# A change to a kernel

A Trainium2 kernel in raw Bass. Each change is traced through the code before it is run; then its result is given, and at the end why.

## The inputs

From the reference program:

~~~python
kernel_name = 'mk_xattn_ffn_d1_seqx_r4_061e3f'
~~~

The reference program's inputs, by name, type and shape:

~~~text
x: float32 [16, 100, 512]
ctx_2048: float32 [16, 361, 512]
itok_BxS_0_1023: int32 [16, 100]
L0_xattn_W_kvc: float32 [512, 128]
L0_xattn_W_dq: float32 [512, 192]
L0_xattn_W_uq: float32 [192, 2048]
L0_xattn_W_qr: float32 [192, 1024]
L0_xattn_W_uk: float32 [128, 2048]
L0_xattn_W_kr: float32 [128, 64]
L0_xattn_W_uv: float32 [128, 2048]
L0_xattn_W_o: float32 [2048, 512]
L0_ffn_gate_w: float32 [1408, 512]
L0_ffn_up_w: float32 [1408, 512]
L0_ffn_down_w: float32 [512, 1408]
L0_ffn_gate_s: float32 [1408]
L0_ffn_up_s: float32 [1408]
L0_ffn_down_s: float32 [512]
~~~

## The kernel

This version passes the check below. Parts that the changes do not touch are left out, as marked.

~~~python
from contextlib import ExitStack
import numpy as np
import concourse.bass as bass
from concourse import mybir
F32 = mybir.dt.float32
F32R = mybir.dt.float32r
I32 = mybir.dt.int32
BF16 = mybir.dt.bfloat16
ALU = mybir.AluOpType
ACT = mybir.ActivationFunctionType
AX = mybir.AxisListType
P = 128
NB, LQ, LK, D = 16, 100, 361, 512
H, HD, R = 16, 128, 64
KVC, QC = 128, 192
LOOKBACK = 8
WIN = LOOKBACK + 1
# ... lines 18 to 21 left out
KC = D // P
TOK = NB * LQ
GQ = 7
GK = GQ * WIN
HALF = P // 2
GR = P
GROUPS = 3
GSTART = (0, 13, 26)
STEP = 40
STEPS = 8
TB = STEP * STEPS
BLOCKS = TOK // TB
BG = STEPS * GROUPS
ALLG = BLOCKS * BG
PERIOD = 5
HH = H // 2
SR = GQ * HH
SK = 2 * SR
LT = 80
NLT = TB // LT
ROW = KVC + R
KT = 3
# ... lines 44 to 55 stand in the diff
    def __call__(self, b, k):
        return b * self.per + k
def build(nc, a):
    with ExitStack() as whole:
        def sb(name, shape, dt=F32, stack=whole):
# ... lines 61 to 67 stand in the diff
        rows = sb("rows", [LT, NLT, D])
        with ExitStack() as plain:
            rowsT32 = sb("rowsT32", [P, KC, TB], F32, plain)
# ... lines 71 to 73 left out
        ln_q = NormStage("lnq", sb, sem, rows, rowsT32, None, ps, ident)
        ln_f = NormStage("lnf", sb, sem, rows, rowsT, four, ps, ident)
# ... lines 76 to 80 left out
        qc_mm = sem("qc_mm")
        ffn = {}
        with ExitStack() as places:
# ... lines 84 to 91 left out
                ffn["raw"] = sb("ffn_raw", [P, IC, WR], F32, plain)
            ffn["lo"] = sb("ffn_lo", [P, IC, WR], F32R, places)
            ffn["hi_front"] = sb("hi_front", [P, FRONT, WR], F32R, places)
            ffn["unread"] = sb("unread", [P, WR], F32, places)
        w = {}
        for name, shape, dt in (
            ("wvo_hi", [P, H, D], F32R), ("wvo_lo", [P, H, D], F32R),
            ("wl_hi", [P, H, P], F32R), ("wl_lo", [P, H, P], F32R), ("wl_2", [P, H, P], F32R),
            ("wr_hi", [P, H, R], F32R), ("wr_lo", [P, H, R], F32R), ("wr_2", [P, H, R], F32R),
# ... lines 101 to 107 stand in the diff
        build_setup(nc, a, w, ps, ident, table, rows, rowsT32, four32, ln_q, qc_mm)
        with ExitStack() as ctx:
            with nc.Block() as block:
                shared = build_attention(nc, block, ctx, a, w, ffn, ps, ident, table, x1, rows, rowsT32, four,
                                         ln_q, ln_f, sums, qc_mm)
                build_ffn(nc, block, ctx, a, ffn, ps, ident, x1, rows, rowsT, four, ln_f, sums, scale, shared,
                          low_mass, low_any, low_flag)
def compress(pe, b, m, w, rowsT, ps, ln, qc_mm):
    pe.wait_ge(ln.hi_ok, Count(NLT)(b, NLT))
    for c in range(KC):
        last = pe.matmul(ps[:, m, 0:TB], w["wdq"][:, c, m * P:(m + 1) * P], rowsT[:, c, :],
                         start=(c == 0), stop=(c == KC - 1))
    last.then_inc(qc_mm, 1)
def build_setup(nc, a, w, ps, ident, table, rows, rowsT, four, ln, qc_mm):
    with ExitStack() as ctx:
        def sb(name, shape, dt=F32, stack=ctx):
            return stack.enter_context(nc.sbuf_tensor(name, shape, dt))
        def sem(name):
            return ctx.enter_context(nc.semaphore(name))
        RAWS = 4
        UQ, UK, UV, QR, WO = 0, 2 * P, 3 * P, 4 * P, 5 * P
        HW = WO + D
        with ExitStack() as plain:
            raw = [sb(f"ctx_raw{i}", [P, KC, TROWS], F32, plain) for i in range(RAWS)]
        lo = [sb(f"ctx_lo{i}", [P, KC, TROWS], F32R) for i in range(RAWS)]
# ... lines 133 to 145 stand in the diff
        part = [sb(f"tab_part{i}", [P, KT, ROW]) for i in range(2)]
        tab = [sb(f"tab{i}", [P, KT, ROW]) for i in range(2)]
        segh = sb("segh", [P, ALLG], I32)
# ... lines 149 to 155 stand in the diff
        sink = sb("sink", [P, KT, R])
        wkv_raw = four[:, :, 0:ROW]
        wkvcT = four[:, :, ROW:ROW + P]
        wkr = sb("wkr", [P, R])
        wkv = sb("wkv", [P, KC, 2 * ROW], F32R)
        hw = [sb(f"head_w{i}", [P, HW]) for i in range(2)]
        w_in, kr_in, seg_in, rk_in, const_in, mask_in = (
            sem(s) for s in ("w_in", "kr_in", "seg_in", "rk_in", "const_in", "mask_in"))
        ctx_in = [sem(f"ctx_in{i}") for i in range(RAWS)]
        hw_in = [sem(f"head_in{i}") for i in range(2)]
        fold, fold_ev, wkv_hi, wkv_lo = (sem(s) for s in ("fold", "fold_ev", "wkv_hi", "wkv_lo"))
        pad, sums, mean, ctx_hi, ctx_lo = (sem(s) for s in ("pad", "sums", "mean", "ctx_hi", "ctx_lo"))
        mm, part_ev, tab_sum, rope_c, rope_s, tab_done = (
            sem(s) for s in ("mm", "part_ev", "tab_sum", "rope_c", "rope_s", "tab_done"))
# ... lines 170 to 176 stand in the diff
                turn(n, 0, n)
            with eng.Fori(1, NB // 4) as q:
                for i in range(4):
                    turn(4 * q + i, q, i)
        with nc.Block() as block:
            @block.sync
            def _(sp):
                def load_ctx(n, i):
                    sp.dma_start(raw[i][:, :, 0:LK], a["ctxT"][bass.ds(n, 1), :, :, :].rearrange("o p c k -> (o p) c k")
                                 ).then_inc(ctx_in[i], 16)
                def load_head(n, i):
                    sp.dma_start(hw[i][:, :], a["head_w"][bass.ds(n, 1), :, :].rearrange("o p c -> (o p) c")
                                 ).then_inc(hw_in[i], 16)
                sp.dma_start(wkvcT, a["wkvcT"].rearrange("p (c k) -> p c k", c=KC)).then_inc(kr_in, 16)
# ... lines 191 to 197 stand in the diff
                load_ctx(1, 1)
                load_head(0, 0)
                sp.dma_start(rows[:, :, :], a["x"][0:TB, :].rearrange("(t p) d -> p t d", p=LT)).then_inc(x_in, 16)
# ... lines 201 to 213 left out
                    sp.wait_ge(r_lo, 2 * n - 2)
                    load_head(n, n % 2)
                sp.wait_ge(const_in, 80)
# ... lines 217 to 222 stand in the diff
                pool.dma_start(w["mask"][:, :], a["mask"]).then_inc(const_in, 16)
                pool.dma_start(w["cosq"][:, :, :], a["cosq"]).then_inc(const_in, 16)
# ... lines 225 to 231 stand in the diff
                    for hf in range(2):
                        pool.tensor_tensor(rc[:, :, 32 * hf:32 * hf + 32], t[:, :, KVC + 32 * hf:KVC + 32 * hf + 32],
                                           cosk[:, :, :], ALU.mult).then_inc(rope_c, 1)
                        pool.tensor_tensor(rs[:, :, 32 * hf:32 * hf + 32],
                                           t[:, :, KVC + 32 - 32 * hf:KVC + 64 - 32 * hf],
                                           sink[:, :, 32 * hf:32 * hf + 32], ALU.mult).then_inc(rope_s, 1)
                    pool.wait_ge(rope_c, 2 * n + 2)
                    pool.wait_ge(rope_s, 2 * n + 2)
                    pool.tensor_tensor(t[:, :, KVC:ROW], rc[:, :, :], rs[:, :, :], ALU.add).then_inc(tab_done, 1)
                    pool.wait_ge(tab_done, n + 1)
                    pool.dma_start(table_rows[bass.ds(n, 1), :, :, :].rearrange("o p t c -> (o p) t c"),
                                   t[:, :, :]).then_inc(tab_out[i % 2], 16)
                    if isinstance(n, int) and n == 0:
                        ln.root(pool, 0)
# ... lines 246 to 256 stand in the diff
                act.wait_ge(fold_ev, 1)
                act.wait_ge(w_in, 16)
                act.activation(wkv[:, :, 0:ROW], wkv_raw[:, :, :], ACT.Copy).then_inc(wkv_hi, 1)
                def high_context(n, q, i):
                    act.wait_ge(ctx_in[i], 16 * (q + 1))
                    if not isinstance(n, int) or n >= 2:
                        act.wait_ge(mm, n - 1)
                    for c in range(KC):
# ... lines 265 to 274 stand in the diff
                    act.activation(part[i % 2][:, :, :], ps[:, b:b + 3, ROW:2 * ROW], ACT.Copy).then_inc(part_ev, 1)
                    act.wait_ge(l_mm, n + 1)
                    for k, name in enumerate(("wl_hi", "wl_2")):
                        act.activation(w[name][:, bass.ds(n, 1), :].rearrange("p o c -> p (o c)"),
                                       ps[:, 6, k * P:(k + 1) * P], ACT.Copy).then_inc(l_hi, 1)
                    act.wait_ge(v_mm, n + 1)
                    act.activation(w["wvo_hi"][:, bass.ds(n, 1), :].rearrange("p o c -> p (o c)"), ps[:, 7, :],
                                   ACT.Copy).then_inc(v_hi, 1)
                    for k, name in enumerate(("wr_hi", "wr_2")):
                        act.activation(w[name][:, bass.ds(n, 1), :].rearrange("p o c -> p (o c)"),
                                       hw[i % 2][:, QR + k * R:QR + (k + 1) * R], ACT.Copy).then_inc(r_hi, 1)
# ... lines 286 to 292 stand in the diff
                turns(act, turn)
                high_weights(NB - 1, NB - 1)
                for t in range(NLT):
                    ln.high(act, 0, t, (0, 1))
            @block.vector
            def _(dve):
                done = [0]
                def link(ins):
                    done[0] += 1
                    ins.then_inc(chain, 1)
                    dve.wait_ge(chain, done[0])
                def key_mask_work():
                    neg = w["neg_all"][:, :].rearrange("p (g j) -> p g j", j=WIN)
                    link(dve.tensor_copy(seghf[:, :], segh[:, :]))
                    link(dve.tensor_tensor(keyh[:, :, :], seghf[:, :].unsqueeze(2).to_broadcast([P, ALLG, WIN]),
                                           joff9[:, :].unsqueeze(1).to_broadcast([P, ALLG, WIN]), ALU.add))
                    link(dve.tensor_scalar(neg, keyh[:, :, :], 0.0, float(LK - 1), ALU.max, ALU.min))
# ... lines 310 to 327 stand in the diff
                                         blocks32[:, :].unsqueeze(1).to_broadcast([P, GROUPS, GK])))
                    dve.memset(done_mark[:, :], 0.0).then_inc(index_ok, 1)
                dve.wait_ge(wkv_hi, 1)
                dve.tensor_tensor(wkv[:, :, ROW:2 * ROW], wkv_raw[:, :, :], wkv[:, :, 0:ROW].bitcast(F32),
                                  ALU.subtract).then_inc(wkv_lo, 1)
                def low_weights(n, q, i):
# ... lines 334 to 337 left out
                    dve.tensor_tensor(tab[i % 2][:, :, :], ps[:, b:b + 3, 0:ROW], part[i % 2][:, :, :],
                                      ALU.add).then_inc(tab_sum, 1)
                    def at(name, rows=slice(0, P)):
                        return w[name][rows, bass.ds(n, 1), :].rearrange("p o c -> p (o c)")
                    dve.wait_ge(l_hi, 2 * n + 2)
                    dve.tensor_tensor(at("wl_lo"), ps[:, 6, 0:P], at("wl_hi").bitcast(F32),
                                      ALU.subtract).then_inc(l_lo, 1)
                    low = slice(R, P)
                    dve.tensor_tensor(at("wl_2", low), ps[low, 6, P:2 * P], at("wl_2", low).bitcast(F32),
                                      ALU.subtract).then_inc(l_lo, 1)
                    dve.wait_ge(v_hi, n + 1)
                    dve.tensor_tensor(at("wvo_lo"), ps[:, 7, :], at("wvo_hi").bitcast(F32),
                                      ALU.subtract).then_inc(v_lo, 1)
                    dve.wait_ge(r_hi, 2 * n + 2)
                    dve.tensor_tensor(at("wr_lo"), hw[i % 2][:, QR:QR + R], at("wr_hi").bitcast(F32),
                                      ALU.subtract).then_inc(r_lo, 1)
                    dve.tensor_tensor(at("wr_2", low), hw[i % 2][low, QR + R:QR + 2 * R],
# ... lines 355 to 362 stand in the diff
                        index_work()
                    if isinstance(n, int):
                        for piece in ((0, 1, 2, 3), (4,), (5,), (6,))[n]:
                            ln.piece(dve, 0, piece, x_in)
# ... lines 367 to 370 left out
            def _(pe):
# ... lines 372 to 377 left out
                def turn(n, q, i):
                    later = not isinstance(n, int)
                    b = 3 * (i % 2)
                    pe.wait_ge(ctx_hi, n + 1)
# ... lines 382 to 390 left out
                    pe.wait_ge(ctx_lo, n + 1)
# ... lines 392 to 408 left out
                pe.wait_ge(tab_sum, NB - 1)
# ... lines 410 to 413 left out
class NormStage:
    def __init__(self, tag, sb, sem, rows, t_hi, t_lo, ps, ident):
        self.rows, self.t_hi, self.t_lo, self.ps, self.ident = rows, t_hi, t_lo, ps, ident
# ... lines 417 to 421 left out
        self.stats_ok, self.power_ok, self.aggr_ok, self.var_ok, self.rstd_ok, self.norm_ok, self.turned, \
            self.hi_ok, self.lo_ok = (
                sem(f"{tag}_{s}") for s in ("stats", "power", "aggr", "var", "rstd", "norm", "turned", "hi", "lo"))
# ... lines 425 to 428 left out
    def variance(self, dve, b):
# ... lines 430 to 434 left out
        dve.tensor_scalar(self.var[:, :], self.mv[:, :, 1], EPS, None, ALU.add).then_inc(self.var_ok, 1)
# ... lines 436 to 439 left out
    def normalise(self, dve, b, t):
        dve.wait_ge(self.rstd_ok, self.c1(b, 1))
        dve.tensor_scalar(self.rows[:, t, :], self.rows[:, t, :], self.mv[:, t, 0:1],
                          self.rstd[:, t:t + 1], ALU.subtract, ALU.mult).then_inc(self.norm_ok, 1)
# ... lines 444 to 453 left out
    def high(self, act, b, t, banks):
        act.wait_ge(self.turned, self.c4(b, t + 1))
        act.activation(self.t_hi[:, :, t * LT:(t + 1) * LT], self._bank(t, banks), ACT.Copy).then_inc(self.hi_ok, 1)
    def low(self, dve, b, t, banks):
        dve.wait_ge(self.hi_ok, self.c4(b, t + 1))
        cols = slice(t * LT, (t + 1) * LT)
        dve.tensor_tensor(self.t_lo[:, :, cols], self._bank(t, banks), self.t_hi[:, :, cols].bitcast(F32),
                          ALU.subtract).then_inc(self.lo_ok, 1)
    def piece(self, dve, b, n, x_in, loads=1):
        if n == 0:
            dve.wait_ge(x_in, 16 * loads)
# ... lines 465 to 478 left out
class Residual:
    def __init__(self, tag, sem, rows, src, dst):
        self.src, self.dst, self.rows = src, dst, rows
        self.loaded = [sem(f"{tag}_in{i}") for i in range(2)]
        self.summed = sem(f"{tag}_sum")
        self.stored = [sem(f"{tag}_out{i}") for i in range(2)]
    def _tile(self, ap, b, t):
        return ap[bass.ds(b * TB + t * LT, LT), :]
    def load(self, sp, b, t, fresh=False):
# ... lines 488 to 491 left out
    def store(self, sp, b, t):
        sp.wait_ge(self.summed, Count(NLT)(b, t + 1))
        sp.dma_start(self._tile(self.dst, b, t), self.rows[t % 2][:, :]).then_inc(self.stored[t % 2], 16)
    def start(self, sp, b, fresh=False):
# ... lines 496 to 504 left out
    def add(self, dve, b, t, done, bank):
        i = t % 2
        dve.wait_ge(self.loaded[i], b * 32 + 16 * (t // 2) + 16)
        dve.wait_ge(done, Count(NLT)(b, t + 1))
        dve.tensor_tensor(self.rows[i][:, :], bank, self.rows[i][:, :], ALU.add).then_inc(self.summed, 1)
    def finish(self, sp):
        for s in self.stored:
            sp.wait_ge(s, 32 * BLOCKS)
def build_attention(nc, block, ctx, a, w, ffn, ps, ident, table, x1, rows, rowsT, four, ln, ln_f, sums, qc_mm):
    def sb(name, shape, dt=F32, stack=ctx):
        return stack.enter_context(nc.sbuf_tensor(name, shape, dt))
    def sem(name):
        return ctx.enter_context(nc.semaphore(name))
    E = 2 * GROUPS
# ... lines 519 to 524 stand in the diff
    rot = [sb(f"rot{i}", [GR, GROUPS, 2, R]) for i in range(2)]
    rc = sb("rot_c", [GR, GROUPS, R])
    rs = sb("rot_s", [GR, GROUPS, R])
    q_lat = sb("q_lat", [P, 2, TB, HH])
    with ExitStack() as s1:
        pf = [sb(f"prob_wide{i}", [P, E, GK], stack=s1) for i in range(2)]
        pt = [sb(f"probT{i}", [P, GROUPS * SK], stack=s1) for i in range(2)]
    with ExitStack() as s2:
        oT = sb("oT", [P, KC, TB], stack=s2)
    with ExitStack() as s3:
# ... lines 535 to 542 stand in the diff
    sd = [sb(f"score_shift{i}", [P, E, WIN]) for i in range(2)]
    ex = [sb(f"score_exp{i}", [P, E, WIN]) for i in range(2)]
    tot = sb("exp_sum", [P, E])
    inv = sb("exp_inv", [P, E])
    pn = sb("prob", [P, E, WIN])
    res = Residual("res", sem, sums, a["x"], x1)
    x_in, ffn_x_in, tick = sem("x_in"), sem("x1_in"), sem("waited_tick")
    ffn_in = [sem(f"ffn_in{c}") for c in range(IC)]
    whi_ok, wlo_ok = sem("ffn_hi_ok"), sem("ffn_lo_ok")
# ... lines 552 to 557 stand in the diff
        sem(s) for s in ("t_mm", "t_ev", "s_mm", "s_red", "s_scl", "s_max", "s_sub", "s_exp",
                         "s_sum", "s_inv", "s_pn", "pf_ok"))
    p_mm, p_ev, av_mm, lat_ev = (sem(s) for s in ("p_mm", "p_ev", "av_mm", "lat_ev"))
    oh_ok, ol_ok, oh_mm, o_mm, oT_act, oT_dve, bt_mm = (
# ... lines 562 to 568 stand in the diff
    def key_bank(s):
        return 4 if s == 1 else 2
    def q_bank(o):
        return o % 4 if o < 20 else o - 16
    def q_dst(o):
        kind, h = q_out[o]
        return q_lat[:, h % 2, :, h // 2] if kind == "lat" else q_rope[:, :, h]
    def side_tokens(s, side):
# ... lines 577 to 579 left out
        at = side * (GQ - 1)
# ... lines 581 to 591 left out
    def split_high(act, c):
        act.wait_ge(ffn_in[c], 16)
        act.activation(ffn_high(ffn, c), ffn["raw"][:, c, :], ACT.Copy).then_inc(whi_ok, 1)
    def split_low(dve, c):
        dve.wait_ge(whi_ok, c + 1)
        dve.tensor_tensor(ffn["lo"][:, c, :], ffn["raw"][:, c, :], ffn_high(ffn, c).bitcast(F32),
                          ALU.subtract).then_inc(wlo_ok, 1)
    @block.sync
    def _(sp):
        def body(b, first, last):
            sp.wait_ge(ln.turned, c4(b, NLT))
            if not last:
                sp.dma_start(rows[:, :, :], a["x"][bass.ds((b + 1) * TB, TB), :]
                             .rearrange("(t p) d -> p t d", p=LT)).then_inc(x_in, 16)
            else:
                for s in res.stored:
                    sp.wait_ge(s, 32)
                sp.dma_start(rows[:, :, :], x1[0:TB, :].rearrange("(t p) d -> p t d", p=LT)
                             ).then_inc(ffn_x_in, 16)
# ... lines 611 to 633 stand in the diff
            kr = kvg[:, s, :, KVC:ROW]
            pool.wait_ge(gath[s], gathered(b))
            if s >= 2:
                pool.wait_ge(tr_mm, c8(b, s - 1))
            if s >= 1 or not first:
                pool.wait_ge(rot_ok, c8(b, s))
            pool.tensor_tensor(rc[:, :, :].rearrange("p g (h r) -> p g h r", h=2),
                              kr.rearrange("p g (h r) -> p g h r", h=2),
                              w["cosq"][:, bass.ds(ph, GROUPS), :].unsqueeze(2)
                              .to_broadcast([GR, GROUPS, 2, R // 2]), ALU.mult).then_inc(rot_cs, 1)
            for hf in range(2):
                pool.tensor_tensor(rs[:, :, 32 * hf:32 * hf + 32], kr[:, :, 32 - 32 * hf:64 - 32 * hf],
                                  w["sinq"][:, bass.ds(ph, GROUPS), 32 * hf:32 * hf + 32],
                                  ALU.mult).then_inc(rot_cs, 1)
            pool.wait_ge(rot_cs, c24(b, 3 * s + 3))
            pool.tensor_tensor(rot[s % 2][:, :, :, :], rc[:, :, :].unsqueeze(2).to_broadcast([GR, GROUPS, 2, R]),
                              rs[:, :, :].unsqueeze(2).to_broadcast([GR, GROUPS, 2, R]), ALU.add).then_inc(rot_ok, 1)
# ... lines 651 to 677 stand in the diff
        for c in range(IC):
            pool.dma_start(ffn["raw"][:, c, :], a["ffn_w"][c]).then_inc(ffn_in[c], 16)
    @block.tensor
    def _(pe):
        def query(b, o):
            kind, h = q_out[o]
# ... lines 684 to 695 left out
        def turn_keys(b, s):
            pe.wait_ge(rot_ok, c8(b, s + 1))
            if s >= 2:
                pe.wait_ge(t_ev, c8(b, 1 if s == 2 else s))
                pe.wait_ge(tr_ev, c8(b, 1 if s == 2 else s))
# ... lines 701 to 714 left out
        def mask_and_rope(b, s):
            pe.wait_ge(tr_ev, c8(b, s + 1))
# ... lines 717 to 727 left out
        def latent(b, s):
            pe.wait_ge(t_ev, c8(b, s + 1))
# ... lines 730 to 737 left out
        def turn_probs(b, s):
            pe.wait_ge(idx_ok, 1)
            pe.wait_ge(pf_ok, c8(b, s + 1))
            if s >= 1:
                pe.wait_ge(p_ev, c16(b, 2 * s))
            for g in range(GROUPS):
                for e in range(2):
                    for side in range(2):
                        lo = side * HALF
                        at = g * SK + e * SR
# ... lines 748 to 750 left out
        def values(b, s):
# ... lines 752 to 759 left out
            last.then_inc(av_mm, 1)
# ... lines 761 to 822 left out
    def _(act):
        def split_compressed(b):
            for m, dst in enumerate((qc_hi, q2_hi)):
                act.wait_ge(qc_mm, c2(b, m + 1))
                act.activation(dst[:, :], ps[:, m, 0:TB], ACT.Copy).then_inc(qc_hi_ok, 1)
        def take_rope_keys(b, s):
            act.wait_ge(tr_mm, c8(b, s + 1))
            if s >= 2:
                act.wait_ge(s_mm, c16(b, 2 * s - 2))
            act.activation(ktr[s % 2][:, :], ps[:, key_bank(s) + 1, 0:GROUPS * GR], ACT.Copy).then_inc(tr_ev, 1)
        def take_latent_keys(b, s):
            act.wait_ge(t_mm, c8(b, s + 1))
            act.activation(ktn[s % 2][:, :], ps[:, key_bank(s), 0:GROUPS * GR], ACT.Copy).then_inc(t_ev, 1)
        def exps(b, s):
            act.wait_ge(s_sub, c8(b, s + 1))
            act.activation(ex[s % 2][:, :, :], sd[s % 2][:, :, :], ACT.Exp).then_inc(s_exp, 1)
        def take_probs(b, s):
            act.wait_ge(p_mm, c8(b, s + 1))
            for side in range(2):
                act.activation(pt[s % 2][side * HALF:side * HALF + GK, :], ps[0:GK, 4 + side, 0:GROUPS * SK],
                               ACT.Copy).then_inc(p_ev, 1)
        def take_values(b, s):
            act.wait_ge(av_mm, c8(b, s + 1))
            for side in range(2):
                if side:
                    act.wait_ge(lat_ev, c16(b, 2 * s + 1))
                act.activation(
                    side_tokens(s, side), ps[:, 6 + side, 0:GROUPS * SK].rearrange("p (g e r) -> p g e r", g=GROUPS, e=2),
                    ACT.Copy).then_inc(lat_ev, 1)
        def high_latent(b, h):
# ... lines 853 to 855 left out
            act.activation(o_hi[h % 2][:, :], q_lat[:, h % 2, :, h // 2], ACT.Copy).then_inc(oh_ok, 1)
        def body(b, first, last):
            if first:
                split_compressed(b)
            for o in range(0, len(q_out), 2):
# ... lines 861 to 864 left out
                act.activation(q_dst(o), ps[:, q_bank(o), 0:TB], ACT.Copy).then_inc(q_act, 1)
# ... lines 866 to 900 left out
            for m in (0, 2):
                act.activation(oT[:, m, :], ps[:, 4 + m, 0:TB], ACT.Copy).then_inc(oT_act, 1)
        blocks_of(act, body)
    @block.vector
    def _(dve):
        def split_compressed(b):
            for m, (hi, lo) in enumerate(((qc_hi, qc_lo), (q2_hi, q2_lo))):
                dve.wait_ge(qc_hi_ok, c2(b, m + 1))
                dve.tensor_tensor(lo[:, :], ps[:, m, 0:TB], hi[:, :].bitcast(F32),
                                  ALU.subtract).then_inc(qc_lo_ok, 1)
        def window(b, s):
# ... lines 912 to 917 left out
            dve.scalar_tensor_tensor(
# ... lines 919 to 922 left out
                op0=ALU.mult, op1=ALU.add).then_inc(s_scl, 1)
            dve.wait_ge(s_scl, c8(b, s + 1))
            dve.tensor_reduce(mx[:, :], sa[:, :, :], AX.X, ALU.max).then_inc(s_max, 1)
            dve.wait_ge(s_max, c8(b, s + 1))
            dve.tensor_tensor(sd[s % 2][:, :, :], sa[:, :, :],
                              mx[:, :].unsqueeze(2).to_broadcast([P, E, WIN]),
                              ALU.subtract).then_inc(s_sub, 1)
        def probs(b, s):
            dve.wait_ge(s_exp, c8(b, s + 1))
            dve.tensor_reduce(tot[:, :], ex[s % 2][:, :, :], AX.X, ALU.add).then_inc(s_sum, 1)
            dve.wait_ge(s_sum, c8(b, s + 1))
            dve.reciprocal(inv[:, :], tot[:, :]).then_inc(s_inv, 1)
            dve.wait_ge(s_inv, c8(b, s + 1))
            dve.tensor_tensor(pn[:, :, :], ex[s % 2][:, :, :],
                              inv[:, :].unsqueeze(2).to_broadcast([P, E, WIN]),
                              ALU.mult).then_inc(s_pn, 1)
            dve.wait_ge(s_pn, c8(b, s + 1))
            if s >= 2:
                dve.wait_ge(p_mm, c8(b, s - 1))
            dve.tensor_tensor(
# ... lines 943 to 945 left out
                .to_broadcast([P, E, GQ, WIN]), ALU.mult).then_inc(pf_ok, 1)
        def low_latent(b, h):
# ... lines 948 to 950 left out
            dve.tensor_tensor(o_lo[h % 2][:, :], q_lat[:, h % 2, :, h // 2], o_hi[h % 2][:, :].bitcast(F32),
                              ALU.subtract).then_inc(ol_ok, 1)
# ... lines 953 to 993 left out
def build_ffn(nc, block, ctx, a, ffn, ps, ident, x1, rows, rowsT, four, ln, sums, scale, attention,
              low_mass, low_any, low_flag):
    def sem(name):
        return ctx.enter_context(nc.semaphore(name))
    w_lo, h_hi, h_lo, act_g, hf, oT = (ffn[s] for s in ("lo", "h_hi", "h_lo", "silu", "hidden", "yT"))
    xT_hi, xT_lo = rowsT, four
    attn_res, attn_turn_back, attn_add_back, x_in, split_high, split_low, wlo_ok = attention
    s_in, tail_in, tail_out = sem("scale_in"), sem("tail_in"), sem("tail_out")
    mass_ok, any_step, any_mm, flag_ok = (sem(s) for s in ("mass_ok", "any_step", "any_mm", "flag_ok"))
    res = Residual("fres", sem, sums, x1, a["out"])
    g_mm, u_mm, silu_ok, hf_ok, hh_ok, hl_ok, d_mm, d_act, d_dve, y_mm = (
        sem(s) for s in ("g_mm", "u_mm", "silu_ok", "hf_ok", "hh_ok", "hl_ok", "d_mm", "d_act", "d_dve", "y_mm"))
    cI, c4, c2 = Count(IC), Count(NLT), Count(2)
    @block.sync
    def _(sp):
        def body(b, first, last):
            if not last:
                sp.wait_ge(ln.turned, c4(b, NLT))
                sp.dma_start(rows[:, :, :], x1[bass.ds((b + 1) * TB, TB), :]
                             .rearrange("(t p) d -> p t d", p=LT)).then_inc(x_in, 16)
# ... lines 1014 to 1024 left out
        sp.wait_ge(ln.turned, NLT * BLOCKS)
# ... lines 1026 to 1029 left out
        for t in range(2, NLT):
            sp.wait_ge(res.summed, NLT * (BLOCKS - 1) + t + 1)
            sp.dma_start(tail[1][t * LT:(t + 1) * LT, :], rows[:, t, :]).then_inc(tail_out, 16)
        for s in res.stored:
            sp.wait_ge(s, 32 * (BLOCKS - 1) + 16)
# ... lines 1035 to 1043 left out
    def _(pe):
# ... lines 1045 to 1060 left out
        def body(b, first, last_block, some_low):
            pe.wait_ge(ln.lo_ok, c4(b, NLT))
            for c in range(IC):
# ... lines 1064 to 1080 left out
                for which, done in ((0, g_mm), (1, u_mm)):
                    product(which, "hi", xT_hi, KC - 1, start=False, stop=True).then_inc(done, 1)
# ... lines 1083 to 1087 left out
            for m in range(KC):
# ... lines 1089 to 1107 left out
                product("hi", h_hi, IC - 1, start=False, stop=True).then_inc(d_mm, 1)
# ... lines 1109 to 1121 left out
    def _(act):
# ... lines 1123 to 1130 left out
        def high(b, c):
            act.wait_ge(hf_ok, cI(b, c + 1))
            act.activation(h_hi[:, c, :], hf[:, c % 2, :], ACT.Copy).then_inc(hh_ok, 1)
# ... lines 1134 to 1165 left out
    def _(dve):
# ... lines 1167 to 1171 left out
        def low(b, c):
            dve.wait_ge(hh_ok, cI(b, c + 1))
            dve.tensor_tensor(h_lo[:, c, :], hf[:, c % 2, :], h_hi[:, c, :].bitcast(F32),
                              ALU.subtract).then_inc(hl_ok, 1)
        def add_back(b, t):
            res.add(dve, b, t, y_mm, ps[0:LT, 6 + t % 2, :])
        def body(b, first, last):
            for c in range(IC):
# ... lines 1180 to 1183 left out
                dve.scalar_tensor_tensor(out=hf[:, c % 2, :], in0=ps[:, 2 + c % 2, 0:TB],
                                         scalar=scale[:, IC + c:IC + c + 1], in1=act_g[:, c % 2, :],
                                         op0=ALU.mult, op1=ALU.mult).then_inc(hf_ok, 1)
# ... lines 1187 to 1199 left out
            for m in range(KC):
# ... lines 1201 to 1204 left out
                if m % 2:
                    dve.wait_ge(d_mm, c4(b, m + 1))
                    dve.tensor_scalar(oT[:, m, :], ps[:, 4 + m % 2, 0:TB],
                                      scale[:, 2 * IC + m:2 * IC + m + 1], None, ALU.mult).then_inc(d_dve, 1)
# ... lines 1209 to 1211 left out
            if last:
# ... lines 1213 to 1215 left out
                for t in range(2, NLT):
                    dve.wait_ge(y_mm, c4(b, t + 1))
                    dve.tensor_tensor(rows[:, t, :], ps[0:LT, 6 + t % 2, :], rows[:, t, :],
                                      ALU.add).then_inc(res.summed, 1)
# ... lines 1220 to 1224 left out
def constants():
    import numpy as np
    f = np.float32
    half = R // 2
    inv_freq = (1.0 / (f(10000.0) ** (np.arange(half, dtype=f) / f(half)))).astype(f)
    ang = np.arange(LK, dtype=f)[:, None] * inv_freq
    cos, sin = np.cos(ang).astype(f), np.sin(ang).astype(f)
    kpos = np.minimum(np.arange(TROWS), LK - 1).reshape(KT, P).T
    first = np.array([s * STEP + g for s in range(TOK // STEP) for g in GSTART])
    side = np.arange(P) // HALF
# ... lines 1235 to 1253 stand in the diff
           L0_xattn_W_uk, L0_xattn_W_kr, L0_xattn_W_uv, L0_xattn_W_o, L0_ffn_gate_w, L0_ffn_up_w,
           L0_ffn_down_w, L0_ffn_gate_s, L0_ffn_up_s, L0_ffn_down_s):
    import numpy as np
    import concourse.bacc as bacc
# ... lines 1258 to 1268 stand in the diff
    arrays["wkr"] = np.asarray(L0_xattn_W_kr)
    arrays["wdq"] = twice(np.asarray(L0_xattn_W_dq).reshape(KC, P, QC).transpose(1, 0, 2))
    uq = twice(np.asarray(L0_xattn_W_uq).reshape(QC, H, HD).transpose(1, 2, 0))
    uk = np.asarray(L0_xattn_W_uk).reshape(KVC, H, HD).transpose(1, 2, 0)
    uv = np.asarray(L0_xattn_W_uv).reshape(KVC, H, HD).transpose(1, 2, 0)
    qr = np.asarray(L0_xattn_W_qr).reshape(QC, H, R).transpose(1, 0, 2)
    arrays["head_w"] = np.concatenate([uq, uk, uv, qr[:, :P], np.concatenate([qr[:, P:], qr[:, P:]], 1),
                                       np.asarray(L0_xattn_W_o).reshape(H, HD, D)], -1)
    gate, up = (np.asarray(m).reshape(IC, P, KC, P).transpose(0, 3, 2, 1).reshape(IC, P, KC * P)
                for m in (L0_ffn_gate_w, L0_ffn_up_w))
# ... lines 1279 to 1285 stand in the diff
        aps[name] = nc.dram_tensor(name + "_dram", arrays[name].shape, mybir.dt.from_np(arrays[name].dtype),
                                   kind="ExternalInput").ap()
    aps["out"] = nc.dram_tensor("out_dram", [TOK, D], F32, kind="ExternalOutput").ap()
    build(nc, aps)
    r = run_bass_kernel_spmd(nc, [{name + "_dram": v for name, v in arrays.items()}], core_ids=[0])
    return r.results[0]["out_dram"].reshape(NB, LQ, D)
~~~

## The check

Each version is built for the chip and then run in the instruction-level simulator with its race detector on. The run must end, and the outputs must be finite and agree with the reference within bounds. A version can fail by a data race, a semaphore race, a deadlock, NaN or inf, wrong values, a read of memory that it has not written, or a refusal by the build. The simulator fills memory that was never written with NaN and refuses most reads of bytes that still belong to an earlier tile.

## Change 1, to the kernel above

~~~diff
--- before.py
+++ after.py
@@ -44,12 +44,17 @@
 TROWS = KT * P
 SLOTS = STEPS
 FAR = -2.0 ** 127
+MEANS = WIN
+FIRST_ROW = LOOKBACK
+WTOK = 2 * GQ * GROUPS
+WSTEPS = 3
+WROWS = WSTEPS * WTOK
+WSETS = (STEPS + WSTEPS - 1) // WSTEPS
 IC = INTER // P
 WR = 2 * KC * P + D
 FRONT = 7
 EARLY = 3
 AHEAD = 3
-WR = 2 * KC * P + D
 class Count:
     def __init__(self, per):
         self.per = per
@@ -61,7 +66,7 @@
             return stack.enter_context(nc.sbuf_tensor(name, shape, dt))
         def sem(name):
             return whole.enter_context(nc.semaphore(name))
-        table = nc.dram_tensor("kv_table", [NB * TROWS, ROW], F32, kind="Internal").ap()
+        table = nc.dram_tensor("kv_table", [FIRST_ROW + NB * TROWS, ROW], F32, kind="Internal").ap()
         x1 = nc.dram_tensor("x1_rows", [TOK, D], F32, kind="Internal").ap()
         ps = whole.enter_context(nc.psum_tensor("ps", [P, 8, 512], F32))
         ident = sb("ident", [P, P])
@@ -101,7 +106,7 @@
             ("wdq", [P, KC, 2 * P], F32),
             ("mask", [P, GK], F32), ("other", [P, P], BF16), ("blocks", [P, GROUPS * GK], BF16),
             ("cosq", [GR, PERIOD * GROUPS, R // 2], F32),
-            ("sinq", [GR, PERIOD * GROUPS, R], F32), ("idx_all", [GR, ALLG], I32),
+            ("sinq", [GR, PERIOD * GROUPS, R], F32), ("idx_all", [WROWS, BLOCKS * WSETS], I32),
             ("neg_all", [P, ALLG * WIN], F32),
         ):
             w[name] = sb(name, shape, dt)
@@ -133,13 +138,11 @@
         hi = [sb("ctx_hi0", [P, KC, TROWS], F32R)]
         ksum = [sb(f"ctx_sum{i}", [P, KC]) for i in range(2)]
         with ExitStack() as index:
-            segp = sb("segp", [GR, ALLG], I32, index)
-            base = sb("row_base", [GR, ALLG], F32, index)
-            joff = sb("joff", [GR, 1], F32, index)
-            segf = sb("segf", [GR, ALLG], F32, index)
-            key = sb("key", [GR, ALLG], F32, index)
-            empty = sb("empty", [GR, ALLG], F32, index)
-            over = sb("over", [GR, ALLG], F32, index)
+            segw = sb("segw", [WROWS, BLOCKS * WSETS], I32, index)
+            base = sb("row_base", [WROWS, BLOCKS * WSETS], F32, index)
+            segf = sb("segf", [WROWS, BLOCKS * WSETS], F32, index)
+            empty = sb("empty", [WROWS, BLOCKS * WSETS], F32, index)
+            over = sb("over", [WROWS, BLOCKS * WSETS], F32, index)
             other32 = sb("other32", [P, P], F32, index)
             blocks32 = sb("blocks32", [P, GK], F32, index)
         hi.append(sb("ctx_hi1", [P, KC, TROWS], F32R))
@@ -149,7 +152,7 @@
         seghf = sb("seghf", [P, ALLG])
         joff9 = sb("joff9", [P, WIN])
         keyh = sb("keyh", [P, ALLG, WIN])
-        zero = sb("zero", [P, KC, TROWS - LK - 1])
+        zero = sb("zero", [P, KC, TROWS - LK - MEANS])
         rc = sb("rope_cos", [P, KT, R])
         rs = sb("rope_sin", [P, KT, R])
         cosk = sb("cosk", [P, KT, R // 2])
@@ -170,7 +173,7 @@
         tab_out = [sem(f"tab_out{i}") for i in range(2)]
         l_mm, l_hi, l_lo, v_mm, v_hi, v_lo, r_hi, r_lo = (
             sem(s) for s in ("l_mm", "l_hi", "l_lo", "v_mm", "v_hi", "v_lo", "r_hi", "r_lo"))
-        chain, x_in = sem("index_chain"), sem("first_rows_in")
+        chain, x_in, front_in = sem("index_chain"), sem("first_rows_in"), sem("front_rows")
         index_ok, done_mark = sem("index_ok"), sb("done_mark", [1, 1])
         def turns(eng, turn, first=0):
             for n in range(4):
@@ -191,7 +194,7 @@
                 sp.dma_start(wkr[:, :], a["wkr"]).then_inc(kr_in, 16)
                 sp.dma_start(wkv_raw[:, :, 0:KVC], a["wkvc"]).then_inc(w_in, 16)
                 load_ctx(0, 0)
-                for dst, name in ((segp, "segp"), (segh, "segh"), (base, "row_base"), (joff, "joff"), (joff9, "joff9")):
+                for dst, name in ((segw, "segw"), (segh, "segh"), (base, "row_base"), (joff9, "joff9")):
                     sp.dma_start(dst[:, :], a[name]).then_inc(seg_in, 16)
                 sp.dma_start(other32[:, :], a["other"]).then_inc(mask_in, 16)
                 sp.dma_start(blocks32[:, :], a["blocks"]).then_inc(mask_in, 16)
@@ -217,6 +220,9 @@
             @block.gpsimd
             def _(pool):
                 pool.memset(zero[:, :, :], 0.0).then_inc(pad, 1)
+                pool.wait_ge(pad, 1)
+                pool.dma_start(table[0:FIRST_ROW, :].rearrange("r (q c) -> (r q) c", c=FIRST_ROW * ROW // P),
+                               zero[:, 0, 0:FIRST_ROW * ROW // P]).then_inc(front_in, 16)
                 pool.dma_start(cosk[:, :, :], a["cosk"]).then_inc(rk_in, 16)
                 pool.dma_start(sink[:, :, :], a["sink"]).then_inc(rk_in, 16)
                 pool.dma_start(ident[:, :], a["ident"]).then_inc(const_in, 16)
@@ -225,7 +231,7 @@
                 pool.dma_start(w["sinq"][:, :, :], a["sinq"]).then_inc(const_in, 16)
                 pool.dma_start(w["wdq"][:, :, :], a["wdq"]).then_inc(const_in, 16)
                 pool.wait_ge(rk_in, 32)
-                table_rows = table.rearrange("(b t p) c -> b p t c", t=KT, p=P)
+                table_rows = table[FIRST_ROW:, :].rearrange("(b t p) c -> b p t c", t=KT, p=P)
                 def rope(n, q, i):
                     t = tab[i % 2]
                     pool.wait_ge(tab_sum, n + 1)
@@ -246,11 +252,12 @@
                 turns(pool, rope)
                 for i in range(2):
                     pool.wait_ge(tab_out[i], 16 * (NB // 2))
+                pool.wait_ge(front_in, 16)
             @block.scalar
             def _(act):
                 act.wait_ge(pad, 1)
                 for half in (*lo, hi[0]):
-                    act.activation(half[:, :, LK + 1:TROWS], zero[:, :, :], ACT.Copy)
+                    act.activation(half[:, :, LK + MEANS:TROWS], zero[:, :, :], ACT.Copy)
                 act.wait_ge(fold, 1)
                 act.activation(wkv_raw[:, :, KVC:ROW], ps[:, 7, 0:KC * R].rearrange("p (c r) -> p c r", c=KC),
                                ACT.Copy).then_inc(fold_ev, 1)
@@ -265,10 +272,12 @@
                         act.activation(hi[i % 2][:, c, 0:LK], raw[i][:, c, 0:LK], ACT.Copy,
                                        accum_out=ksum[i % 2][:, c:c + 1]).then_inc(sums, 1)
                     act.wait_ge(sums, KC * (n + 1))
-                    act.activation(raw[i][:, :, LK:LK + 1], ksum[i % 2][:, :].rearrange("p (c o) -> p c o", o=1),
+                    act.activation(raw[i][:, :, LK:LK + MEANS],
+                                   ksum[i % 2][:, :].unsqueeze(2).to_broadcast([P, KC, MEANS]),
                                    ACT.Copy, scale=1.0 / LK).then_inc(mean, 1)
                     act.wait_ge(mean, n + 1)
-                    act.activation(hi[i % 2][:, :, LK:LK + 1], raw[i][:, :, LK:LK + 1], ACT.Copy).then_inc(ctx_hi, 1)
+                    act.activation(hi[i % 2][:, :, LK:LK + MEANS], raw[i][:, :, LK:LK + MEANS],
+                                   ACT.Copy).then_inc(ctx_hi, 1)
                 def high_weights(n, i):
                     act.wait_ge(mm, n + 1)
                     b = 3 * (i % 2)
@@ -286,7 +295,7 @@
                 def turn(n, q, i):
                     if isinstance(n, int) and n == 1:
                         act.wait_ge(index_ok, 1)
-                        act.activation(hi[1][:, :, LK + 1:TROWS], zero[:, :, :], ACT.Copy)
+                        act.activation(hi[1][:, :, LK + MEANS:TROWS], zero[:, :, :], ACT.Copy)
                     high_context(n, q, i)
                     if not isinstance(n, int) or n >= 1:
                         high_weights(n - 1, i - 1)
@@ -310,18 +319,16 @@
                     link(dve.tensor_tensor(neg, neg, keyh[:, :, :], ALU.not_equal))
                     link(dve.tensor_scalar(neg, neg, NEG, None, ALU.mult))
                 def index_work():
-                    dve.wait_ge(seg_in, 80)
-                    link(dve.tensor_copy(segf[:, :], segp[:, :]))
-                    link(dve.tensor_scalar(key[:, :], segf[:, :], joff[:, 0:1], 0.0, ALU.add, ALU.max))
-                    link(dve.tensor_scalar(key[:, :], key[:, :], float(LK - 1), None, ALU.min))
+                    dve.wait_ge(seg_in, 64)
+                    link(dve.tensor_copy(segf[:, :], segw[:, :]))
                     link(dve.tensor_scalar(empty[:, :], segf[:, :], 0.0, None, ALU.is_lt))
                     link(dve.tensor_scalar(over[:, :], segf[:, :], float(LK - 1 + LOOKBACK), None, ALU.is_gt))
                     link(dve.tensor_tensor(empty[:, :], empty[:, :], over[:, :], ALU.add))
-                    link(dve.tensor_scalar(over[:, :], key[:, :], -1.0, float(LK), ALU.mult, ALU.add))
+                    link(dve.tensor_scalar(over[:, :], segf[:, :], -1.0, float(LK + LOOKBACK), ALU.mult, ALU.add))
                     link(dve.tensor_tensor(over[:, :], over[:, :], empty[:, :], ALU.mult))
-                    link(dve.tensor_tensor(key[:, :], key[:, :], over[:, :], ALU.add))
-                    link(dve.tensor_tensor(key[:, :], key[:, :], base[:, :], ALU.add))
-                    link(dve.tensor_copy(w["idx_all"][:, :], key[:, :]))
+                    link(dve.tensor_tensor(segf[:, :], segf[:, :], over[:, :], ALU.add))
+                    link(dve.tensor_tensor(segf[:, :], segf[:, :], base[:, :], ALU.add))
+                    link(dve.tensor_copy(w["idx_all"][:, :], segf[:, :]))
                     dve.wait_ge(mask_in, 32)
                     link(dve.tensor_copy(w["other"][:, :], other32[:, :]))
                     link(dve.tensor_copy(w["blocks"][:, :].rearrange("p (g k) -> p g k", g=GROUPS),
@@ -355,8 +362,8 @@
                                       at("wr_2", low).bitcast(F32), ALU.subtract).then_inc(r_lo, 1)
                 def turn(n, q, i):
                     dve.wait_ge(ctx_hi, n + 1)
-                    dve.tensor_tensor(lo[i][:, :, 0:LK + 1], raw[i][:, :, 0:LK + 1], hi[i % 2][:, :, 0:LK + 1].bitcast(F32),
-                                      ALU.subtract).then_inc(ctx_lo, 1)
+                    dve.tensor_tensor(lo[i][:, :, 0:LK + MEANS], raw[i][:, :, 0:LK + MEANS],
+                                      hi[i % 2][:, :, 0:LK + MEANS].bitcast(F32), ALU.subtract).then_inc(ctx_lo, 1)
                     if not isinstance(n, int) or n >= 1:
                         low_weights(n - 1, q, i - 1)
                     if isinstance(n, int) and n == 0:
@@ -519,6 +526,7 @@
     sides = (slice(0, HALF), slice(HALF, P))
     qc_hi, qc_lo, q2_hi, q2_lo = (four[:, i, :] for i in range(4))
     kvg = sb("gathered", [GR, SLOTS, GROUPS, ROW])
+    win = [sb(f"key_rows{i}", [WROWS, WIN * ROW]) for i in range(2)]
     ktn = [sb(f"key_latT{i}", [P, GROUPS * GR]) for i in range(2)]
     ktr = [sb(f"key_ropeT{i}", [P, GROUPS * GR]) for i in range(2)]
     q_rope = sb("q_rope", [P, TB, HH])
@@ -535,8 +543,8 @@
         o_hi = [sb(f"o_hi{i}", [P, TB], F32R, stack=s3) for i in range(2)]
         o_lo = [sb(f"o_lo{i}", [P, TB], F32R, stack=s3) for i in range(2)]
     ctx.enter_context(nc.sbuf_tensor("shared_space", [P, 2 * E * GK + 2 * GROUPS * SK + 32], F32))
-    idx = sb("idx", [GR, BG], I32)
-    waited = sb("waited", [GR, STEPS])
+    idx = sb("idx", [WROWS, WSETS], I32)
+    waited = sb("waited", [WROWS, WSETS])
     sc = sb("score", [P, E, WIN])
     sa = sb("score_scaled", [P, E, WIN])
     mx = sb("score_max", [P, E])
@@ -552,6 +560,8 @@
     qc_hi_ok, qc_lo_ok, q_mm, q_act, q_dve = (
         sem(s) for s in ("qc_hi_ok", "qc_lo_ok", "q_mm", "q_act", "q_dve"))
     idx_ok, rot_cs, rot_ok = (sem(s) for s in ("idx_ok", "rot_cos_sin", "rot_ok"))
+    win_in = [sem(f"key_rows_in{i}") for i in range(WSETS)]
+    lone_in = sem("lone_rows_in")
     gath = [sem(f"gathered{i}") for i in range(SLOTS)]
     tr_mm, tr_ev = sem("tr_mm"), sem("tr_ev")
     t_mm, t_ev, s_mm, s_red, s_scl, s_max, s_sub, s_exp, s_sum, s_inv, s_pn, pf_ok = (
@@ -562,7 +572,9 @@
         sem(s) for s in ("oh_ok", "ol_ok", "oh_mm", "o_mm", "oT_act", "oT_dve", "bt_mm"))
     c1, c2, c4, c8, c16, c12, c24 = (Count(n) for n in (1, 2, NLT, STEPS, 16, 12, 24))
     def gathered(b):
-        return 16 * GROUPS * (b + 1)
+        return 16 * 2 * GROUPS * (b + 1)
+    def rows_in(b):
+        return 16 * (b + 1)
     q_out = [("lat", h) for h in range(H)] + [("rope", h) for h in range(HH)]
     def tiles_at(s):
         return {STEPS - 3: (0, 1), STEPS - 2: (2, 3)}.get(s, ())
@@ -611,23 +623,44 @@
             if not first:
                 res.rest(sp, b - 1)
             res.start(sp, b, fresh=first)
+            if first:
+                for side in range(2):
+                    lone = side * HALF + GK
+                    sp.dma_start(kvg[lone:lone + 1, :, :, :].rearrange("p s g r -> p (s g r)"),
+                                 table[0:SLOTS * GROUPS, :].rearrange("(o q) r -> o (q r)", o=1)).then_inc(lone_in, 16)
+                for s in range(STEPS):
+                    spread(0, s, True)
+            if not last:
+                for s in range(STEPS):
+                    spread(b + 1, s, False)
+        def spread(b, s, first):
+            k = s // WSTEPS
+            if s == 0:
+                sp.wait_ge(win_in[k], rows_in(b))
+            if not first:
+                sp.wait_ge(av_mm, c8(b - 1, s + 1))
+            if s and s % WSTEPS == 0:
+                sp.wait_ge(win_in[k], rows_in(b))
+            for g in range(GROUPS):
+                for side in range(2):
+                    at = (s % WSTEPS) * WTOK + (2 * g + side) * GQ
+                    sp.dma_start(kvg[side * HALF:side * HALF + GK, s, g, :], win[k % 2][at:at + GQ, :]
+                                 ).then_inc(gath[s], 16)
         blocks_of(sp, body)
     @block.gpsimd
     def _(pool):
-        def gather(b, s, first=False):
-            if not first:
-                pool.wait_ge(av_mm, c8(b - 1, s + 1))
-                pool.tensor_tensor(waited[:, s:s + 1], ident[:, 0:1], ident[:, 0:1], ALU.add).then_inc(tick, 1)
-            elif s == 0:
-                pool.tensor_tensor(waited[:, s:s + 1], ident[:, 0:1], ident[:, 0:1], ALU.add).then_inc(tick, 1)
-            for g in range(GROUPS):
-                k = s * GROUPS + g
-                pool.indirect_dma_start(
-                    out=kvg[:, s, g, :], out_offset=None, in_=table,
-                    in_offset=bass.IndirectOffsetOnAxis(ap=idx[:, k:k + 1], axis=0),
-                ).then_inc(gath[s], 16)
+        def gather(b, k):
+            if k == 2:
+                for s in range(WSTEPS):
+                    pool.wait_ge(gath[s], gathered(b))
+            pool.tensor_tensor(waited[:, k:k + 1], ident[0:WROWS, 0:1], ident[0:WROWS, 0:1], ALU.add).then_inc(tick, 1)
+            n = WTOK * min(WSTEPS, STEPS - WSTEPS * k)
+            pool.indirect_dma_start(
+                out=win[k % 2][0:n, :], out_offset=None, in_=table,
+                in_offset=bass.IndirectOffsetOnAxis(ap=idx[0:n, k:k + 1], axis=0),
+            ).then_inc(win_in[k], 16)
         def load_index(b):
-            pool.tensor_copy(idx[:, :], w["idx_all"][:, bass.ds(b * BG, BG)]).then_inc(idx_ok, 1)
+            pool.tensor_copy(idx[:, :], w["idx_all"][:, bass.ds(b * WSETS, WSETS)]).then_inc(idx_ok, 1)
             pool.wait_ge(idx_ok, c1(b, 1))
         def rotate(b, s, first):
             ph = ((b * STEPS + s) % PERIOD) * GROUPS
@@ -651,27 +684,24 @@
         def body(b, first, last):
             if first:
                 load_index(0)
-                gather(0, 0, True)
-                gather(0, 1, True)
+                gather(0, 0)
+                gather(0, 1)
+                pool.wait_ge(lone_in, 32)
                 rotate(0, 0, True)
-                gather(0, 2, True)
                 rotate(0, 1, True)
-                for s in (3, 4):
-                    gather(0, s, True)
-                rotate(0, 2, True)
-                for s in range(3, STEPS):
-                    if s + 2 < STEPS:
-                        gather(0, s + 2, True)
+                gather(0, 2)
+                for s in range(2, STEPS):
                     rotate(0, s, True)
             else:
                 for s in range(STEPS):
                     rotate(b, s, False)
             if not last:
+                pool.wait_ge(tick, Count(WSETS)(b, WSETS))
+                load_index(b + 1)
+                gather(b + 1, 0)
+                gather(b + 1, 1)
                 ln.root(pool, b + 1)
-                pool.wait_ge(tick, Count(STEPS)(b, 1))
-                load_index(b + 1)
-                for s in range(STEPS):
-                    gather(b + 1, s)
+                gather(b + 1, 2)
         blocks_of(pool, body)
         ln_f.root(pool, 0)
         pool.wait_ge(av_mm, BLOCKS * STEPS)
@@ -1235,19 +1265,22 @@
     slot = np.minimum(np.arange(P) % HALF, GK - 1)
     tok = first[None, :] + (side * GQ + slot // WIN)[:, None]
     qpos = tok[:, :PERIOD * GROUPS] % LQ
+    at = np.arange(WROWS)
+    step = np.minimum(WSTEPS * np.arange(WSETS)[None, :] + (at // WTOK)[:, None], STEPS - 1)
+    begin = np.array(GSTART)[at % WTOK // (2 * GQ)] + at % (2 * GQ)
+    wintok = np.concatenate([(b * STEPS + step) * STEP + begin[:, None] for b in range(BLOCKS)], 1)
     row = np.arange(P) % HALF // HH
     rowtok = first[None, :] + (side * GQ + np.minimum(row, GQ - 1))[:, None]
     same = row[:, None] == (np.arange(GK) // WIN)[None, :]
     query = np.arange(P)[:, None] % HALF
     other = (query < GQ) & (query != row[None, :])
     blocks = (query < GQ) & (query == (np.arange(GK) // WIN)[None, :])
-    return tok, rowtok, {
+    return wintok, rowtok, {
         "ident": np.eye(P, dtype=f),
         "mask": same.astype(f), "other": other.astype(f), "blocks": np.where(blocks, f(FAR), f(0)),
         "cosk": cos[kpos], "sink": np.concatenate([-sin[kpos], sin[kpos]], -1),
         "cosq": cos[qpos], "sinq": np.concatenate([sin[qpos], -sin[qpos]], -1),
-        "row_base": (tok // LQ * TROWS).astype(f),
-        "joff": (slot % WIN - LOOKBACK).astype(f)[:, None],
+        "row_base": (wintok // LQ * TROWS).astype(f),
         "joff9": np.broadcast_to((np.arange(WIN) - LOOKBACK).astype(f), (P, WIN)),
     }
 def kernel(x, ctx_2048, itok_BxS_0_1023, L0_xattn_W_kvc, L0_xattn_W_dq, L0_xattn_W_uq, L0_xattn_W_qr,
@@ -1258,11 +1291,11 @@
     from concourse.bass_utils import run_bass_kernel_spmd
     def twice(m):
         return np.concatenate([m, m[..., P:]], -1)
-    tok, rowtok, arrays = constants()
+    wintok, rowtok, arrays = constants()
     seg = np.asarray(itok_BxS_0_1023).reshape(TOK)
     arrays["x"] = np.asarray(x).reshape(TOK, D)
     arrays["ctxT"] = np.asarray(ctx_2048).reshape(NB, LK, KC, P).transpose(0, 3, 2, 1)
-    arrays["segp"] = seg[tok]
+    arrays["segw"] = seg[wintok]
     arrays["segh"] = seg[rowtok]
     arrays["wkvc"] = np.asarray(L0_xattn_W_kvc).reshape(KC, P, KVC).transpose(1, 0, 2)
     arrays["wkvcT"] = np.asarray(L0_xattn_W_kvc).T
@@ -1279,7 +1312,7 @@
     arrays["ffn_w"] = np.concatenate([gate, up, np.asarray(L0_ffn_down_w).T.reshape(IC, P, D)], -1)
     arrays["ffn_scale"] = np.concatenate(
         [np.asarray(m).reshape(-1, P).T for m in (L0_ffn_gate_s, L0_ffn_up_s, L0_ffn_down_s)], -1)
-    nc = bacc.Bacc("TRN2", target_bir_lowering=False, num_devices=1)
+    nc = bacc.Bacc("TRN2", target_bir_lowering=False, num_devices=1, dynamic_dma_scratch_size=4096)
     aps = {}
     for name in arrays:
         arrays[name] = np.ascontiguousarray(arrays[name])
~~~

### Trace

1. The diff, hunk by hunk.
 - Constants: MEANS=9, FIRST_ROW=8, WTOK=42, WSTEPS=3, WROWS=126, WSETS=3; a duplicate `WR` goes.
 - `kv_table` grows by 8 front rows. `idx_all` becomes [126, BLOCKS*3].
 - Setup: `segw`, `base`, `segf`, `empty`, `over` take the new shape; `segp`, `joff`, `key` go; `zero` narrows to 384-361-9=14 columns.
 - `front_in` is added, with a DMA of zeros to the front rows. Four `seg_in` loads remain (64).
 - Context columns 361..369 take the mean. Index arithmetic is rewritten.
 - Attention: `win[2]`, `win_in[3]`, `lone_in`, `spread` on SP, one gather per three steps on the Pool queue, the `gathered` count doubled.
 - Host: `wintok`, `segw`, `dynamic_dma_scratch_size=4096`.

2. Sizes. TOK=1600, TB=320, BLOCKS=5, BG=24, ALLG=120, GK=63, SR=56, SK=112, ROW=192. `win` holds 9*192=1728 words, 6912 bytes per partition, 13824 for two. `idx_all` shrinks from 480 to 60 bytes and `idx`, `waited` by about 100. The scratch is cut to 4096, where the Trainium skill's SBUF page gives 16 KiB, so 12288 bytes come back. Growth of `win` is 13824 against 12288 + about 600 freed: some 900 bytes net in attention, with unseen slack. In setup the index group loses several 480-byte arrays. The total cannot be formed; the scratch change looks made for this.

3. Front DMA: `table[0:8,:]` with `c = 8*192//128 = 12` becomes [128, 12]; the source `zero[:,0,0:12]` has 14 columns, so it fits. `pool.wait_ge(pad, 1)` precedes it, so the zeros are written. `pool.wait_ge(front_in, 16)` ends the setup block. `zero` is only read afterwards. Closed.

4. Zero and mean columns. `half[:, :, 370:384]` is 14 wide, equal to `zero`. `raw[i][:, :, LK:LK+MEANS]` is [128,4,9]; the broadcast source has the same shape. `raw` has 384 columns. `hi` and `lo` take 0..369. Does the larger write reach bytes that still have a reader? The `lo` tiles alias `raw` by the look of `plain`: raw lies in a closed stack and `lo` is allocated after it, so `raw[i]` and `lo[i]` share bytes when of equal size. `lo[i][:, :, 0:LK+MEANS]` is then written in place from raw's same positions. Padding 370.. is written once in the `lo` bytes, and `load_ctx` touches 0:361 only. The mean write covers 361..369, after the earlier turn's matmul through the wait of the load. Each element lands where it was read, so in-place holds.

5. hi[1] and the index group. hi[1] overlays `index`; `act.wait_ge(index_ok, 1)` guards its padding write in turn 1. Is hi[1] large enough to cover the index group? Its tile is 4*384*4=6144 bytes; the old group used 480*6+4+512+252, the new is 60*5+512+252=1064. The group lies within hi[1]. `keyh`, `seghf`, `joff9` come later and lie outside it. The DMA loads of `segw` go to the same bytes before index work: `dve.wait_ge(seg_in, 64)` with four loads of 16. `blocks32`, `other32` under `mask_in` 32. Closed.

6. Index values. For seg in [0, 368]: row in padded table = seg + (tok//100)*384, front 8 rows shift key -8 to row 0. So row seg..seg+8 covers keys seg-8..seg. Context row k is table row 8+k. For seg=0 the window begins at row 0, the front zeros for batch 0; for batch n it begins in the previous batch's rows 376..383, padded zeros' outputs. For seg > 360, rows reach keys up to 368, mean rows, finite. Masking by `neg` then handles out-of-range keys: keyh clamped vs unclamped, not_equal, NEG. For empty (seg<0 or >368): over=(369-seg)*1, seg+over=369, rows 369..377, keys 361..369. These are LK..LK+8, nine mean rows: LK+MEANS=370 exclusive, so key 369 is the ninth. Correct count: 361..369 is nine. All nine then carry the mean latent; `neg` adds NEG alike to all nine, as the old design gathered its one mean row nine times. With seg<0 the value -1: keys -9..-1, all masked equally, giving uniform weights. For seg=-1..: fine.
 The key latent: with NEG added to a score of moderate size, uniform weights follow either by absorption or by equal scores. But now the rope applied to mean rows: `cosk` uses min(pos, LK-1), so rows 361..369 share one phase and stay identical. Good.

7. Indirect gather semantics. `out=win[k%2][0:n, :]` has 1728 elements per partition, `in_=table` with 192 columns. Does each index fetch a single row of 192, or 1728 contiguous from the row's start? The passing code used out width 192 equal to ROW. Here the row start is index*192 and the run is that of the output; overlapping windows are meant. No printed line states how the builder sets the run. The Trainium skill does not say. This stays an open risk, though the kernel's table shift and mean rows are all written for it. The last row read: batch 15, 15*384+369+8=6137 < 6152, in bounds.

8. Gathered layout. Partition in win: (s%3)*42+(2g+side)*7+token; host: step=3k+at//42, begin=GSTART[at%42//14]+at%14. For g=0, side 1: at%14 = 7..13, token 7+; old tok = first+side*7+slot//9. Matches. `kvg[side*64:side*64+63, s, g, :]` is 63 partitions x 192; source [7, 1728], linear order token*1728+j*192+c, destination partition token*9+j. Element order agrees with 63x192. Shapes differ in form ([63,192] vs [7,1728]) with equal counts 12096. The issue is whether `dma_start` accepts unequal shapes; no printed rule refuses it, and the lone rows' DMA reshapes deliberately to match while this one does not. Source partition remains dim 0, so both are legal for the SBUF partition rule.

9. Lone rows: partitions 63 and 127 of kvg, 8*3*192=4608 words. Source `table[0:24]` is 24*192=4608. Finite table rows. `pool.wait_ge(lone_in, 32)` precedes the first rotate. PE's latent keys reading kvg: `turn_keys` waits `rot_ok`, a Pool op after `lone_in` and `gath[s]`. Closed. Old slots 63 duplicated; masked values only need be finite.

10. Buffer reuse of `win`. Block 0: gather 0 into win[0], 1 into win[1]; gather 2 into win[0] after `gath[0..2] >= 96`. `gathered(0)=96`, and six DMAs of 16 per step. Each full count, so reads of win[0] by steps 0..2 are done. For block 1: gather(1,0) writes win[0], last read by spread of steps 6,7 of block 0; Pool rotated s=6,7, each waiting gath[s]. Gather(1,1) writes win[1], read by steps 3..5; rotated also. Good. gather(b+1,2) waits gath[0..2] at gathered(b+1). 

11. Pool to SP cycle. spread(1,0) waits win_in[0] >= 32 then av_mm 1; sits in SP's body 0 end. SP in body b is before its next body, where `ln.turned` and row loads come. spread(b+1,7) needs av_mm of block b all eight. Before the spreads, SP did `res.rest`, `res.start`; the store of residual tiles of block b comes in body b+1's `res.rest(sp, b)`. Does PE's block b need anything SP issues after the spread? Rows for b+1 were issued at body start. Pool: gather(b+1,0), (b+1,1), then ln.root(b+1), then gather 2 waits gath 0..2 of b+1, satisfied by SP after av_mm(b, 1..3). PE reaching av of block b does not need ln.root(b+1) unless the normalising of b+1 is interleaved within b; DVE in body b may run pieces of b+1, needing root, which Pool issues after all rotates of b. Rotates wait `tr_mm` and `gath`. PE's tr_mm(s) depends on step s's rotation and on earlier steps. ln.root now comes after load_index and two gathers, none waiting on av_mm. No cycle. In the last attention block `x1` load waits `res.stored`; `last` skips spread in that body. In body 0 `spread(0,s)` comes after `res.start(fresh)`, whose waits are left out; they are earlier-placed loads.

12. Index reuse: `pool.wait_ge(tick, Count(3)(b,3))` = 3b+3. idx rewritten by load_index(b+1) while the earlier indirect DMA may read idx for set 2? Gather 2's completion was observed through SP's `win_in[2]` wait and gath[6], gath[7] waits in Pool's rotates: transitive order. The `waited` op gives `tick` before the DMA; `idx_ok` is waited before DMA. Does `spread` order table to kvg overwrites? kvg[s] readers of the block before: PE av_mm(b-1,s+1), and Pool rotate reading kr: rot_ok precedes av_mm. Good. For s=1,2 wait of `win_in[0]` came at s==0; s=3: win_in[1]; s=6: win_in[2]. 

13. `win_in[k]` increments: one DMA of 16 per block; the next increment needs gath of the former block, which follows SP's wait. `gath[s]`: six in flight share one semaphore, but the wait is for the full total 96(b+1), and the next block's increments follow av_mm, after the Pool wait gathered(b). Also PE waits for kvg are through rot_ok; `values` may read kvg after p_ev. From block 1 on, Pool's gather-2 wait on gath[0..2] comes before those in rotate, same value. But in block b+1, SP can increment gath[s] to b+2 only after av_mm(b+1), which needs rotate(b+1). Closed. n for k=2: 42*min(3,2)=84; spread of s=6,7 reaches 83. Good. `waited[:, k]` with 126 partitions from `ident[0:126]`: fine.

14. Scratch of 4096: descriptors for a gather of 126 rows of 6912 bytes. How the ring uses the scratch is not printed; fewer, larger descriptors per gather than before (126 vs 128). The front DMA and constants also go through Pool: `wdq` etc. of 128 rows. ffn weights likewise. These are 128-row transfers; `cosk` [128,3,32] contiguous. `table_rows` store is 128*3 runs. The Trainium skill's hang page names descriptor overflow on the Pool queue for too many descriptors, with no formula for a single limit; no printed line shows it exceeded.

15. Forecast: waits, counts, index ranges and the nine mean rows close. The riskiest new access is the wide gather into `win` over rows past the index; its buffer order closes by `pool.wait_ge(gath[s], gathered(b))`, while its run length and the smaller scratch remain unproven. A pass is the likelier outcome; a build refusal for space or the wide gather is next.

Verdict before the run: it passes the check (chance of passing: 77 in 100).

### Result

The version failed with a data race.

~~~text
RaceCondition: Single-core race (core 0)
WRITE(rot1) without proper synchronization with prior op READ(rot1) which is PE instruction #889, but this WRITE is only synchronized with PE instructions through #841.
Prior Instruction I-2649 :  PE Matmult wait:S[tr_ev]>=7 out=[dt.float32@ps_set+1536:[[4096, 128], [1, 128]]] in=[dt.float32@ident_set:[[128, 128], [1, 128]], dt.float32@rot1_set:[[384, 128], [1, 128]]] start_tensor_calc=True stop_tensor_calc=True is_transpose=True tile_size=(128, 128) tile_position=(0, 0) 
Current Instruction I-1810 :  PL TensorTensor wait:S[rot_cos_sin]>=R[Pool_tmp_1807] out=[dt.float32@rot1_set:[[384, 128], [1, 384]]] in=[dt.float32@rot_c_set:[[192, 128], [64, 3], [0, 2], [1, 64]], dt.float32@rot_s_set:[[192, 128], [64, 3], [0, 2], [1, 64]]] op=AluOpType.add  update:S[rot_ok]++1
~~~

## Trying a fix

The Pool instruction in the message is the last `pool.tensor_tensor` of `rotate`, writing `rot1`. PE #889 is a transpose that reads `rot1`; its `tr_ev` wait of 7 fits `turn_keys(0, 7)`. Pool is ordered only behind PE #841. `rotate` waits on `tr_mm` only where `s >= 2`, so `rotate(1, 1)` has no direct guard against the last reader. Previously `gather(b + 1, s)` made Pool wait for all eight `av_mm` counts of block b. The change removed that `pool.wait_ge(av_mm, ...)`; SP's `spread` passes on only counts 1 to 3 through `gath[0]` to `gath[2]` before this write. A repair must order the first two rotations of a later block after the previous block's last key transposes. `rot0` needs the same guard, so `rotate` is the place that covers both.

~~~diff
--- before.py
+++ after.py
@@ -669,4 +669,6 @@
             if s >= 2:
                 pool.wait_ge(tr_mm, c8(b, s - 1))
+            elif not first:
+                pool.wait_ge(tr_mm, c8(b, 0))
             if s >= 1 or not first:
                 pool.wait_ge(rot_ok, c8(b, s))
~~~

`c8(b, 0)` is 8b, the count after all eight key turns of the previous blocks, so both `rot` buffers are free before steps 0 and 1 write them. The old Pool order waited for the later `av_mm` counts at this point, so the weaker wait should close no cycle. No space is added. `win` and `idx` reuse close through `gath`; a fault in left-out lines, the wide gather's values or shifted tile places could still show. A pass is likelier. Chance of passing: 80 in 100.

The patched version passed the check.

The patched version passed in the simulator, and it was not run on a chip. The patch cures the reported fault on `rot1`, guards `rot0` as well and keeps the moved gathers. The try's statement that `rot0` needs the same guard is not shown: the message names `rot1` alone, and whether step 6's key turn was already ordered through the `av_mm` counts rests on left-out lines of PE's order. For step 0 it asks for one count more than needed: 8b, where 8b - 1 covers `rot[0]`, so that rotation can no longer start before the last key turn. That `tr_mm` counts those reads rests on left-out lines of `turn_keys`. No other place to mend shows.

## Why change 1 failed

The check's rule decides the case: a write must be ordered after every earlier read of the same bytes. Before the change, the Pool queue's wait for `av_mm` 8 gave that order; the last `tr_mm` wait, in `rotate(0, 7)`, asks only for 6. The order matters on a chip too: the Trainium skill's architecture page says that engines run in parallel and that unsynchronised access to the same memory is a real hazard.

The trace in hindsight. No step visited `rot`. Step 12 came nearest: it followed the order that had rested on the moved `av_mm` wait for `kvg` ("Good"), and went no further. The diff deletes `pool.wait_ge(av_mm, c8(b - 1, s + 1))` from Pool, and the printed `rotate` shows `if s >= 2:` before its only `tr_mm` wait. Running s = 0 and 1 of block 1 would have shown that no printed line there waits directly for PE's steps 6 and 7.

Step 11 treated the move only as a question of cycles. Step 13 used the new `gath` order for semaphore counts and never asked which other Pool writes had leaned on the old one. Step 15's claim that the waits "close" is therefore false.

Step 2's sum is slightly off. Freed are 420 bytes of `idx_all`, 84 of `idx` and 20 of `waited`, 524 in all, so the net growth it names is 1012 bytes rather than about 900. The runs did not turn on it. Step 7's doubt about the wide gather did not come true: the patched version, which keeps that gather, passed.

To carry over. When a wait moves from one engine to another, list every later access on the first engine that relied on it, and recheck the first steps of a later block where a guard such as `s >= 2` skips its own wait.
